# A change to a kernel

A Trainium2 kernel in raw Bass. Each change is traced through the code before it is run; then its result is given, and at the end why.

## The kernel

This version passes the check below. Parts that the changes do not touch are left out, as marked.

~~~python
from contextlib import ExitStack
import concourse.bass as bass
from concourse import mybir
from concourse.alu_op_type import AluOpType as ALU
F32 = mybir.dt.float32
BF16 = mybir.dt.bfloat16
F32R = mybir.dt.float32r
ACT = mybir.ActivationFunctionType
AX = mybir.AxisListType
P = 128
B, N, C = 16, 64, 256
L = 1601
H, D = 16, 16
KC = C // P
HH = H // KC
TILES = B * N // P
PAIRS = H // 2
LT = -(-L // P)
LAST = L - (LT - 1) * P
NC4 = 4
# ... lines 21 to 24 left out
CM = CH[:-1] + [LM - CO[-1]]
E, I, TOPK = 16, 176, 4
IS = 2 * I
MT = E * I // P
ST = -(-IS // P)
JT = MT + ST
LANES = 4
ROUND = 12582912.0
BIG = 3.0e38
LN_EPS, Q_EPS, GN_EPS = 1e-5, 1e-8, 1e-5
def perceiver_program(nc, x, ctx_t, mask, wq, wk_t, wv_t, wo, bq, bo_b, bv_b, w_qkvg, w_o, gnw_b, gnb_b,
                      gate_t, w_gu, w_dn, ident, half_sel, group_sel, fold_sel, cos_t, sin_t, decay, expand, bk, out):
    with ExitStack() as ctx:
        def sem(name):
            return ctx.enter_context(nc.semaphore(name))
        def sb(stack, name, shape, dt=F32):
            return stack.enter_context(nc.sbuf_tensor(name, shape, dt))
        events = {}
        def ev(name):
            if name not in events:
                events[name] = sem(name)
            return events[name]
        def need(e, name, t):
            e.wait_ge(ev(name), t + 1)
        def hold(e):
            e.nop(nofuse=True)
        bank_s = [ctx.enter_context(nc.psum_tensor(f"scores{n}", [P, 512], F32)) for n in range(3)]
        bank_t = [ctx.enter_context(nc.psum_tensor(f"turned{n}", [P, 512], F32)) for n in range(2)]
        bank_x = ctx.enter_context(nc.psum_tensor("kv_proj", [P, 512], F32))
        bank_c = ctx.enter_context(nc.psum_tensor("chain", [P, 512], F32))
        bank_o = ctx.enter_context(nc.psum_tensor("attn_out", [P, 512], F32))
        ident_f = sb(ctx, "ident_f", [P, P])
        ident_b = sb(ctx, "ident_b", [P, P], BF16)
        o_all = sb(ctx, "o_all", [P, TILES, C])
        qt_all = sb(ctx, "qt_all", [P, KC, TILES * P])
        wo_qt = sb(ctx, "wo_qt", [P, KC, C], BF16)
        swo_b = sb(ctx, "swo_b", [P, C])
        half = sb(ctx, "half", [P, HH])
# ... lines 63 to 75 stand in the diff
            bks = sb(ph, "bks", [P, KC])
            s_wkv, s_wsp = sem("wkv_loaded"), sem("wkv_split")
            s_raw = [sem(f"ctx_loaded{n}") for n in range(2)]
            s_hi, s_split = sem("ctx_high"), sem("ctx_split")
            s_mk = [sem(f"mask_loaded{s}") for s in range(2)]
            s_k, s_v = sem("k_item_done"), sem("v_item_done")
            s_khi, s_klo, s_vo = sem("keys_high"), sem("keys_low"), sem("values_out")
            s_sc = sem("scores_done")
            s_ttr = sem("scores_masked")
            s_nm = sem("neg_max_ready")
            s_exp = sem("exp_done")
            s_t = sem("turned")
            s_ta, s_td = sem("turned_out_act"), sem("turned_out_dve")
            s_pv = sem("pv_done")
            s_oc = sem("attn_out_copied")
            s_om, s_ot = sem("attn_out_masked"), sem("attn_out_heads")
            s_otk, s_rc, s_tok = sem("attn_tokens"), sem("sums_inverted"), sem("attn_tokens_out")
            s_qm, s_qh, s_qb = sem("queries_masked_done"), sem("queries_high"), sem("queries_set")
            LASTI = TILES - 1
            SLOTS = 2 * PAIRS
            VN = -(-LT // 2)
            VC = [-(-min((c + 1) * CT, LT) // 2) if c < NC4 - 1 else VN for c in range(NC4)]
            def after(e, s, n):
                if not (isinstance(n, int) and n <= 0):
                    e.wait_ge(s, n)
            def load(sp, b, c):
                if not (isinstance(b, int) and b == 0 and c < 2):
                    sp.wait_ge(s_split, 4 * b + c - 1)
                sp.dma_start(raw[c % 2][:, :, 0:CM[c]],
                             ctx_t[b].rearrange("(k p) l -> p k l", p=P)[:, :, CO[c]:CO[c] + CM[c]]).then_inc(s_raw[c % 2], 16)
            def load_mask(sp, b, s):
                for j in range(2):
                    sp.dma_start(mk[s][j * N:(j + 1) * N, :], mask[b]).then_inc(s_mk[s], 16)
            def split(pool, b, c):
                n = 4 * b + c
                pool.wait_ge(s_raw[c % 2], 16 * (2 * b + c // 2 + 1))
                if not (isinstance(b, int) and b == 0):
                    pool.wait_ge(s_k, 8 * b - 3 + c)
                    pool.wait_ge(s_v, VN * b - VN + VC[c])
# ... lines 115 to 117 left out
                pool.tensor_tensor(cx[c][:, 1], raw[c % 2][:, :, 0:CM[c]], cx[c][:, 0].bitcast(F32),
                                   ALU.subtract).then_inc(s_split, 1)
# ... lines 120 to 168 left out
            with ExitStack() as first:
# ... lines 170 to 184 left out
                def lane_sb(name, shape, dt=F32):
                    return [sb(first, f"{name}{a}", shape, dt) for a in lanes]
# ... lines 187 to 245 left out
                    def link(ins):
                        done[0] += 1
                        ins.then_inc(s_wdve, 1)
                        dve.wait_ge(s_wdve, done[0])
# ... lines 250 to 274 left out
                        def each(instruction, after=None, name=None):
                            for a in lanes:
                                if n[0]:
                                    dve.wait_ge(s_link[a], LINKS * r + n[0])
                                if after:
                                    need(dve, after, LANES * r + a)
                                hold(dve)
                                instruction(a).then_inc(ev(name) if name else s_link[a], 1)
                            if not name:
                                n[0] += 1
# ... lines 285 to 320 left out
                def _(pe):
                    pe.wait_ge(ev("w_int_ready"), 1)
                    for m in range(2):
# ... lines 324 to 327 left out
                        mm.then_inc(ev("w_turned"), 1)
# ... lines 329 to 333 left out
                    with pe.Fori(0, TILES // LANES) as r:
                        for a in lanes:
# ... lines 336 to 340 left out
                            mm.then_inc(ev("q_int_turned"), 1)
                        for a in lanes:
                            need(pe, "q_xit_ready", LANES * r + a)
                            for k in range(KC):
                                mm = pe.matmul(bank_q[a][:, 0:C], xit[a][:, k, :], wq_qt[:, k, :],
                                               start=(k == 0), stop=(k == KC - 1))
                            mm.then_inc(ev("q_proj_done"), 1)
                        for a in lanes:
                            need(pe, "q_tok_ready", LANES * r + a)
                            for j in range(KC):
                                mm = pe.transpose(bank_q[a][:, j * P:(j + 1) * P], qtok[a][:, j * P:(j + 1) * P], ident_f[:, :])
                            mm.then_inc(ev("q_turned"), 1)
                        need(pe, "q_set", LANES * r + LANES - 1)
                    pe.wait_ge(s_wsp, 2)
                    for n in range(8):
# ... lines 356 to 358 left out
                        if n < VN:
                            if n:
                                pe.wait_ge(s_vo, n)
# ... lines 362 to 366 left out
            sums = [sb(ph, f"sums{s}", [P, PAIRS]) for s in range(2)]
            rtok = sb(ph, "rtok", [P, 2, PAIRS])
            oc = [sb(ph, f"out_copied{m}", [P, 4, 2, N]) for m in range(KC)]
            om = sb(ph, "out_masked", [P, 4, 2, N])
# ... lines 371 to 387 stand in the diff
                    pool.wait_ge(s_oc, 4 * hs + 4)
                    after(pool, s_ot, hs)
                    hold(pool)
                    pool.tensor_tensor(om[:, :, :, :], oc[m][:, :, :, :],
                                       group[:, :].unsqueeze(1).unsqueeze(3).to_broadcast([P, 4, 2, N]),
                                       ALU.mult).then_inc(s_om, 1)
                    pool.wait_ge(s_om, hs + 1)
                    hold(pool)
                    pool.tensor_tensor(ot[s][:, 4 * m:4 * m + 4, :], om[:, :, 0, :], om[:, :, 1, :], ALU.add).then_inc(s_ot, 1)
                def tile(i, first, last):
                    for h in range(4):
                        hs, s, m = 4 * i + h, h // 2, h % 2
# ... lines 400 to 405 stand in the diff
                            for c in range(NC4):
# ... lines 407 to 417 stand in the diff
                    hs, m, s = 4 * i + h, h % 2, (h // 2) % 2
                    if m == 0 and c == 0:
                        pe.wait_ge(s_qb, 2 * i + h // 2 + 1)
                    pe.wait_ge(s_klo, 4 * hs + c + 1)
                    cols = slice(CO[c], CO[c] + CM[c])
                    for k, (z, keys_part) in enumerate(((0, kh), (1, kh), (0, kl))):
                        for j in range(4):
# ... lines 425 to 427 left out
                            mm = pe.matmul(bank_4[j][:, 0:CM[c]], qb[s][r, m, z].rearrange("p h n -> p (h n)"),
                                           keys_part[r, m, cols], start=(k == 0), stop=(k == 2))
                            if k == 2:
                                mm.then_inc(s_sc, 1)
                def turn(i, u, g):
                    n = SLOTS * i + u
                    if g == 0:
                        pe.wait_ge(s_exp, n + 1)
                        after(pe, s_ta, 3 * n - 1)
                    elif g == 1:
                        after(pe, s_ta, 3 * n)
                    elif g == 2:
                        pe.wait_ge(s_ta, 3 * n + 1)
                    else:
                        pe.wait_ge(s_td, n + 1)
                    for q, lt in enumerate(range(4 * g, min(4 * g + 4, LT))):
                        rows = LAST if lt == LT - 1 else P
                        mm = pe.transpose(bank_t[g % 2][0:rows, q * P:(q + 1) * P],
                                          sm[(u // 4) % 2][u % 4][:, lt * P:lt * P + rows], ident_f[:, :])
                    mm.then_inc(s_t, 1)
                def pv(n, u, b, project):
# ... lines 449 to 451 left out
                    if u % PAIRS == 0:
                        pe.wait_ge(s_vo, VN * b + VN)
                    if project:
                        pe.wait_ge(s_klo, 10 + n)
                    else:
                        pe.wait_ge(s_oc, n - 1)
                        if u == PAIRS - 1:
# ... lines 459 to 464 stand in the diff
                        z = lt % 4
                        mm = pe.matmul(bank[32 * z:32 * z + 32, 0:P], vt[s][0:rows, lt, m * P + 32 * j:m * P + 32 * j + 32],
                                       pt[u % 2][0:rows, lt, :], start=(lt < 4), stop=(lt >= LT - 4), skip_group_check=True)
                    mm.then_inc(s_pv, 1)
                def tokens(b, s, bank):
# ... lines 470 to 474 left out
                    for h in range(2):
                        mm = pe.matmul(bank[r, C + PAIRS * h:C + PAIRS * (h + 1)], ident_f[:, h * N:(h + 1) * N], sums[s][:, :],
                                       start=True, stop=True)
                    mm.then_inc(s_otk, 1)
                def tile(i, first, last):
                    for u in range(SLOTS):
                        n = SLOTS * i + u
                        h, j = u // 4, u % 4
                        b = 2 * i + u // PAIRS
                        project = not (last and h >= 2)
                        valued = u % PAIRS > 0 and not (last and u >= PAIRS)
                        turn(i, u, 0)
                        turn(i, u, 1)
                        if project:
                            if u % PAIRS == 1:
                                after(pe, s_oc, n - 2)
                            else:
# ... lines 492 to 497 stand in the diff
                                pe.wait_ge(s_klo, 9)
                            after(pe, s_oc, n - 1)
                            values(pe, u % PAIRS - 1, bank_v[(u + 1) % 2])
                        turn(i, u, 2)
                        turn(i, u, 3)
                        if u % PAIRS == 4 and not (first and u == 4):
                            if valued:
                                pe.wait_ge(s_vo, VN * (b + 1) + u % PAIRS)
# ... lines 506 to 511 stand in the diff
                        if not (first and u == 0):
                            pv(n - 1, u - 1 if u else SLOTS - 1, 2 * i + (u - 1) // PAIRS, project)
                for c in range(NC4):
                    scores(0, 0, c)
                scores(0, 1, 0)
                tile(0, True, False)
                with pe.Fori(1, LASTI) as i:
                    tile(i, False, False)
                tile(LASTI, False, True)
# ... lines 521 to 526 stand in the diff
                    ii, uu = (i, u) if u < SLOTS else (i + 1, u - SLOTS)
                    h, j = uu // 4, uu % 4
                    s, m = h // 2, h % 2
                    act.wait_ge(s_nm, 4 * ii + h + 1)
# ... lines 531 to 533 left out
                def turned_out(i, u, g):
# ... lines 535 to 539 left out
                    act.activation(pt[u % 2][0:rows, 4 * g:4 * g + k, :],
                                   bank_t[g % 2][0:rows, 0:k * P].rearrange("p (t n) -> p t n", t=k), ACT.Copy).then_inc(s_ta, 1)
                def out_copied(n, u):
                    m, j = (u // 4) % 2, u % 4
                    act.wait_ge(s_pv, n + 1)
                    act.activation(oc[m][:, j, :, :].rearrange("p h n -> p (h n)"), bank_v[(u + 1) % 2][:, 0:P],
                                   ACT.Copy).then_inc(s_oc, 1)
                def tile(i, first, last):
                    for u in range(SLOTS):
                        n = SLOTS * i + u
                        h, j = u // 4, u % 4
                        b = 2 * i + u // PAIRS
                        project = not (last and h >= 2)
                        valued = u % PAIRS > 0 and not (last and u >= PAIRS)
                        if not (first and u < 2):
                            uo = (u - 2) % SLOTS
                            if uo % 4 == 0:
                                after(act, s_om, 4 * i + (u - 2) // 4 - 1)
                            out_copied(n - 2, uo)
                        early = j != 3 and not (last and u + 1 >= SLOTS)
                        late = j == 3 and not (last and u + 1 >= SLOTS)
                        if early:
                            exp(i, u + 1)
                        turned_out(i, u, 0)
                        if late:
                            exp(i, u + 1)
                        if project:
                            keys_high(act, 4 * (h % 2) + j, 9 + n, bank_v[u % 2])
                        if valued:
# ... lines 569 to 574 stand in the diff
                    tile(i, False, False)
# ... lines 576 to 581 stand in the diff
                    hs, m, s = 4 * i + h, h % 2, (h // 2) % 2
                    if c == 0 and m == 0:
                        dve.wait_ge(s_mk[s], 32 * (i + h // 4) + 32)
                        hold(dve)
                    for j in range(4):
# ... lines 587 to 590 left out
                        dve.tensor_tensor_reduce(
                            out=sm[m][j][:, CO[c]:CO[c] + CH[c]], in0=bank_4[j][:, 0:CH[c]],
                            in1=mk[s][:, CO[c]:CO[c] + CH[c]], scale=-1.0, scalar=BIG, op0=ALU.add, op1=ALU.min,
                            accum_out=nmax[:, m, j, c:c + 1]).then_inc(s_ttr, 1)
                    if c == NC4 - 1:
                        dve.wait_ge(s_ttr, 16 * hs + 16)
                        after(dve, s_exp, 4 * hs - 4)
                        hold(dve)
                        dve.tensor_reduce(nmin[:, m, :], nmax[:, m, :, :], AX.X, ALU.min).then_inc(s_nm, 1)
# ... lines 600 to 605 left out
                def tokens_out(b, t, s, bank):
                    r = slice(s * N, (s + 1) * N)
                    dve.wait_ge(s_otk, b + 1)
                    dve.reciprocal(rtok[r, :, :].rearrange("p h a -> p (h a)"), bank[r, C:C + 2 * PAIRS]).then_inc(s_rc, 1)
                    dve.wait_ge(s_rc, b + 1)
                    hold(dve)
                    dve.tensor_tensor(o_all[r, bass.ds(t, 1), :].rearrange("p t (a h d) -> p (t a) h d", a=PAIRS, d=D),
                                      bank[r, 0:C].rearrange("p (a h d) -> p a h d", a=PAIRS, d=D),
                                      rtok[r, :, :].rearrange("p h a -> p a h").unsqueeze(3)
                                      .to_broadcast([N, PAIRS, 2, D]), ALU.mult).then_inc(s_tok, 1)
                def tile(i, first, last):
                    for u in range(SLOTS):
                        n = SLOTS * i + u
                        h, j = u // 4, u % 4
                        turned_out(i, u)
                        if not (last and h >= 2):
                            keys_low(dve, 4 * (h % 2) + j, 9 + n, bank_v[u % 2])
                        if u % PAIRS == 4 and not (first and u == 4):
                            b = 2 * i + u // PAIRS - 1
                            tokens_out(b, i if u > PAIRS else i - 1, 1 - u // PAIRS, bank_v[(u + 1) % 2])
# ... lines 626 to 631 stand in the diff
                tile(0, True, False)
                with dve.Fori(1, LASTI) as i:
# ... lines 634 to 645 stand in the diff
        comb = sb(keep, "comb", [3 * E, TILES * P], BF16)
        wex = sb(keep, "expand", [3 * E, MT, P], BF16)
        mx = sb(keep, "route_max", [P, TILES])
        es = sb(keep, "route_exp", [P, TILES, E])
# ... lines 650 to 660 left out
        s_wex, s_wl = sem("expand_loaded"), [sem(f"expert_w{n}") for n in range(2)]
        s_guh, s_gu, s_dh, s_dp = sem("wgu_high"), sem("wgu_split"), sem("wdn_high"), sem("wdn_split")
        s_ud, s_dn = sem("up_mm"), sem("down_done")
        def load_weights(sp, j, b):
            if not (isinstance(j, int) and j < 2):
                sp.wait_ge(s_dp, j - 1)
            sp.dma_start(wgu[b][:, :, :, :], w_gu[j]).then_inc(s_wl[b], 16)
            sp.dma_start(wdn[b][:, :], w_dn[j]).then_inc(s_wl[b], 16)
        def split_weights(pool, j, b, r):
# ... lines 670 to 676 left out
            pool.tensor_tensor(wgu_p[b][:, 1], wgu[b][:, :, :, :], wgu_p[b][:, 0].bitcast(F32), ALU.subtract).then_inc(s_gu, 1)
# ... lines 678 to 682 left out
            pool.tensor_tensor(wdn_p[b][:, 1], wdn[b][:, :], wdn_p[b][:, 0].bitcast(F32), ALU.subtract).then_inc(s_dp, 1)
        with ExitStack() as ph:
            lanes = range(TILES)
            def lane_sb(name, shape, dt=F32, n=TILES):
                return [sb(ph, f"{name}{a}", shape, dt) for a in range(n)]
            def flat(ap):
                return ap.rearrange("p h d -> p (h d)")
            def halves(ap):
# ... lines 691 to 719 stand in the diff
            ht, x3s = rqt, rkt
            rqb = lane_sb("ret_q_blocks", [P, KC, 2, HH, N], n=2)
            ret = lane_sb("ret_scores", [P, KC, HH * N], n=2)
            gs = lane_sb("gate", [P, C])
            sc = lane_sb("o_scales", [P, 4])
            stats = lane_sb("ln_stats", [P, 6])
            mv = lane_sb("ln_mean_var", [P, 2])
            rstd = lane_sb("ln_rstd", [P, 2])
# ... lines 728 to 747 stand in the diff
            def spread_heads(e, a, m, s):
                q = rqt[a][:, m, s * N:(s + 1) * N].unsqueeze(1).to_broadcast([P, HH, N])
                return e.tensor_tensor(rqb[a % 2][:, m, s], q, half[:, :].unsqueeze(2).to_broadcast([P, HH, N]), ALU.mult)
            @blk.gpsimd
            def _(pool):
                def root(name, on, dst, src, eps):
                    for a in on:
                        need(pool, name, a)
                        hold(pool)
                        pool.tensor_scalar(src(a), src(a), eps, None, ALU.add).then_inc(ev(name + "_eps"), 1)
# ... lines 758 to 768 stand in the diff
                    pool.tensor_tensor(gs[a][:, :], gs[a][:, :], gnw[:, :], ALU.mult).then_inc(ev("gate_wb"), 1)
                def spread_lane(a):
                    need(pool, "rq_ready", a)
                    if a >= 2:
# ... lines 773 to 778 left out
                for k in range(1, TILES + 2):
                    if k + 1 < TILES:
                        spread_lane(k + 1)
                    if k >= 2:
                        root("gn", [k - 2], lambda a: gst[a][:, 2, :], lambda a: gst[a][:, 1, :], GN_EPS)
                root("ln3", lanes, lambda a: rstd[a][:, 1:2], lambda a: mv[a][:, 1:2], LN_EPS)
                for j in range(2):
# ... lines 786 to 792 stand in the diff
                        if n[a]:
                            dve.wait_ge(s_step[a], n[a])
                        if after:
                            need(dve, after, a)
                        instruction(a).then_inc(ev(name) if name else s_step[a], 1)
                        if not name:
# ... lines 799 to 822 stand in the diff
                    zs, zo = slice(8 * z, 8 * z + 8), slice(8 - 8 * z, 16 - 8 * z)
                    return dve.tensor_tensor(rb[a][:, :, zs].rearrange("p (a h) d -> p a h d", a=2), qk(a)[:, :, :, zo],
                                             sint[:, :, zs].unsqueeze(2).to_broadcast([P, 2, H, D // 2]), ALU.mult)
                for one in range(0, TILES, 2):
                    on = [one, one + 1]
                    each(lambda a: dve.tensor_tensor(ra[a][:, :, :].rearrange("p (a h) d -> p a h d", a=2), qk(a),
                                                     cost[:, :, :].unsqueeze(2).to_broadcast([P, 2, H, D]), ALU.mult),
                         after="qk_done", on=on)
# ... lines 831 to 837 left out
                def head_stats(a):
                    on = [a]
                    each(lambda a: dve.tensor_reduce(gst[a][:, 0, :], heads(bank_a[a][:, 0:C]), AX.X, ALU.add),
                         after="yr_done", on=on)
# ... lines 842 to 865 left out
                each(lambda a: dve.tensor_tensor(yc[a][:, :, :], yc[a][:, :, :], by_head(gst[a][:, 2, :]), ALU.mult),
                     after="gn_root")
                each(lambda a: dve.tensor_tensor(flat(yc[a][:, :, :]), flat(yc[a][:, :, :]), gs[a][:, :], ALU.mult),
                     after="gate_wb")
                each(lambda a: dve.tensor_tensor(flat(yc[a][:, :, :]), flat(yc[a][:, :, :]), gb[a][:, :], ALU.add),
                     name="h_ready")
                each(lambda a: dve.tensor_tensor(o_all[:, a, :], o_all[:, a, :], bank_a[a][:, 0:C], ALU.add),
                     after="wo_done")
                norm(lambda a: o_all[:, a, :], "ln3", 1, "xn3_ready")
                for a in lanes:
                    need(dve, "x3h_ready", a)
                    dve.tensor_tensor(x3l[:, :, bass.ds(a * P, P)], x3s[a][:, :, :], x3h[:, :, bass.ds(a * P, P)].bitcast(F32),
                                      ALU.subtract).then_inc(ev("x3l_ready"), 1)
            @blk.scalar
            def _(act):
                def each(after, dst, src, func, done, on=lanes):
# ... lines 882 to 889 stand in the diff
                        each("qk_turned", lambda a: flat(rkt[a][:, :, :]), lambda a: bank_a[a][:, C:2 * C], ACT.Copy, "rk_ready", [k])
                    if k:
                        each("vg_done", lambda a: rv[a][:, :], lambda a: bank_a[a][:, 0:C], ACT.Copy, "rv_ready", [k - 1])
                        each("vg_done", lambda a: gs[a][:, :], lambda a: bank_a[a][:, C:2 * C], ACT.Silu, "gate_ready", [k - 1])
                each("h_turned", lambda a: flat(ht[a][:, :, :]), lambda a: bank_a[a][:, 0:C], ACT.Copy, "ht_ready")
                each("xn3_turned", lambda a: flat(x3s[a][:, :, :]), lambda a: bank_a[a][:, 0:C], ACT.Copy, "x3s_ready")
                for a in lanes:
                    need(act, "x3s_ready", a)
                    act.activation(x3h[:, :, bass.ds((a) * P, P)], x3s[a][:, :, :],
                                   ACT.Copy).then_inc(ev("x3h_ready"), 1)
            @blk.tensor
            def _(pe):
                def turn(after, src, ident, bank, done):
                    for a in lanes:
                        need(pe, after, a)
                        for k in range(KC):
                            mm = pe.transpose(bank(a)[:, k * P:(k + 1) * P], src(a)[:, k * P:(k + 1) * P], ident)
# ... lines 907 to 920 stand in the diff
                        rot = flat(ra[k][:, :, :])
                        for c in range(2 * KC):
                            mm = pe.transpose(bank_a[k][:, c * P:(c + 1) * P], rot[:, c * P:(c + 1) * P], ident_f[:, :])
                        mm.then_inc(ev("qk_turned"), 1)
                    if k:
                        project("rk_ready", lambda a: bank_a[a][:, :], xnt, lambda c: wr[:, c, 2 * C:4 * C], "vg_done", [k - 1])
                def ret_scores(a, m):
# ... lines 928 to 933 left out
                    for s in range(2):
                        mm = pe.matmul(bank_a[a][s * N:(s + 1) * N, :], rkt[a][:, m, s * N:(s + 1) * N],
                                       flat(rqb[a % 2][:, m, s]), start=True, stop=True)
                    mm.then_inc(ev(f"ret_done{m}"), 1)
                def ret_values(a):
                    need(pe, "ret_ready1", a)
                    need(pe, "rv_ready", a)
                    for h in range(H):
                        for s in range(2):
                            mm = pe.matmul(bank_a[a][s * N:(s + 1) * N, h * D:(h + 1) * D],
                                           ret[a % 2][s * N:(s + 1) * N, h // HH, (h % HH) * N:(h % HH + 1) * N],
                                           rv[a][s * N:(s + 1) * N, h * D:(h + 1) * D], start=True, stop=True)
                    mm.then_inc(ev("yr_done"), 1)
# ... lines 947 to 1093 left out
                def link(ins):
                    done[0] += 1
                    ins.then_inc(s_rt, 1)
                    dve.wait_ge(s_rt, done[0])
# ... lines 1098 to 1138 left out
    half = (p[:, None] // D == np.arange(HH)[None]).astype(f)
# ... lines 1140 to 1144 left out
    scale = xscale[None, :] ** (pos[:, None] / f(64))
    inv_freq = f(1.0) / f(10000.0) ** (np.arange(hd, dtype=f) / f(hd))
    sinu = pos[:, None] * inv_freq[None, :]
    cos_t = np.zeros((P, 2, D), f)
    sin_t = np.zeros((P, 2, D), f)
    for a, sc in enumerate((scale, f(1.0) / scale)):
# ... lines 1151 to 1157 left out
    decay = np.where(n >= m, gammas[None, :, None] ** np.maximum(n - m, 0).astype(f), 0.0).astype(f)
    rows = np.arange(MT * P)
    expand = np.zeros((3 * E, MT * P), f)
    for part in range(3):
        for e in range(E):
            expand[part * E + e] = rows // I == e
    expand = expand.reshape(3 * E, MT, P).astype(np.uint16) * np.uint16(0x3F80)
# ... lines 1165 to 1190 left out
        w_qkvg=np.concatenate([heads(g["L0_attn_W_Q"], True), heads(g["L0_attn_W_K"], True),
                               heads(g["L0_attn_W_V"], False), g["L0_attn_W_G"]], 1),
        w_o=g["L0_attn_W_O"], gnw_b=row(g["L0_attn_gn_weight"]), gnb_b=row(g["L0_attn_gn_bias"]),
        gate_t=g["L0_ffn_gate_w"].T, w_gu=np.stack([w_g, w_u], 2), w_dn=w_d,
# ... lines 1195 to 1203 left out
~~~

## The check

Each version is built for the chip and then run in the instruction-level simulator with its race detector on. The run must end, and the outputs must be finite and agree with the reference within bounds. A version can fail by a data race, a semaphore race, a deadlock, NaN or inf, wrong values, a read of memory that it has not written, or a refusal by the build. The simulator fills memory that was never written with NaN and refuses most reads of bytes that still belong to an earlier tile.

## Change 1, to the kernel above

~~~diff
--- before.py
+++ after.py
@@ -63,13 +63,23 @@
         fold = sb(ctx, "fold", [P, 2 * D])
         group = sb(ctx, "group", [P, 2])
         half_exp = sb(ctx, "power", [P, H])
+        values0 = sb(ctx, "values0", [P, LT, C])
+        mask0 = sb(ctx, "mask0", [P, L])
+        wr = values0[:, 0:4 * KC, :].rearrange("p (k z) c -> p k (z c)", k=KC)
+        dec = values0[:, 4 * KC:4 * KC + 4, :].rearrange("p z (h n) -> p (z h) n", n=N)
+        wor = mask0[:, 0:KC * C].rearrange("p (k n) -> p k n", k=KC)
+        gnw, gnb = mask0[:, 2 * C:3 * C], mask0[:, 3 * C:4 * C]
+        gw = mask0[:, 4 * C:4 * C + KC * E].rearrange("p (k n) -> p k n", k=KC)
+        cost = mask0[:, 5 * C:5 * C + 2 * D].rearrange("p (a d) -> p a d", a=2)
+        sint = mask0[:, 5 * C + 2 * D:5 * C + 4 * D].rearrange("p (a d) -> p a d", a=2)
+        s_ld = sem("chain_loaded")
         with ExitStack() as ph:
             raw = [sb(ph, f"ctx_raw{n}", [P, KC, CM[3]]) for n in range(2)]
             cx = [sb(ph, f"ctx_parts{c}", [P, 2, KC, CM[c]], F32R) for c in range(NC4)]
-            mk = [sb(ph, f"mask{s}", [P, L]) for s in range(2)]
+            mk = [mask0, sb(ph, "mask1", [P, L])]
             kh = sb(ph, "keys_hi", [P, KC, LM], F32R)
             kl = sb(ph, "keys_lo", [P, KC, LM], F32R)
-            vt = [sb(ph, f"values{s}", [P, LT, C]) for s in range(2)]
+            vt = [values0, sb(ph, "values1", [P, LT, C])]
             qb = [sb(ph, f"queries{s}", [P, KC, 2, 2, N], F32R) for s in range(2)]
             qm = sb(ph, "queries_masked", [P, KC, 2, N])
             w_kv = sb(ph, "w_kv", [P, 2, 2, KC, C], F32R)
@@ -371,17 +381,122 @@
             ot = [sb(ph, f"out_heads{s}", [P, PAIRS, N]) for s in range(2)]
             bank_4 = [bank_s[0], bank_s[1], bank_s[2], bank_o]
             bank_v = [bank_x, bank_c]
+            xs = sb(ph, "x_tile", [P, C])
+            bo = sb(ph, "bo", [P, C])
+            bv = sb(ph, "bv", [P, C])
+            oi = sb(ph, "o_int", [P, C], BF16)
+            oqt = sb(ph, "o_int_t", [P, KC, P], BF16)
+            fs = sb(ph, "front_scales", [P, 4])
+            fst = sb(ph, "front_stats", [P, 6])
+            fmv = sb(ph, "front_mean_var", [P, 2])
+            frs = sb(ph, "front_rstd", [P, 2])
+            s_bvo, s_xl, s_xb = sem("biases_loaded"), sem("x_tile_loaded"), sem("x_bias_added")
+            s_fd, s_oi, s_oqt, s_y = sem("front_dve"), sem("o_int_ready"), sem("o_int_t_ready"), sem("y_copied")
+            s_mv, s_fe, s_rs, s_xn, s_xnt = (sem("front_moments"), sem("front_var_eps"), sem("front_rstd_ready"), sem("xn2_ready"),
+                                             sem("xn2_t_ready"))
+            s_ft = sem("front_mm")
+            def o_tile(t):
+                return o_all[:, bass.ds(t, 1), :].rearrange("p t c -> p (t c)")
+            def front_pe(pe, t, step, bank):
+                if step == 0:
+                    pe.wait_ge(s_oi, t + 1)
+                    hold(pe)
+                    for k in range(KC):
+                        mm = pe.transpose(bank[:, :].bitcast(BF16)[:, k * P:(k + 1) * P], oi[:, k * P:(k + 1) * P], ident_b[:, :])
+                elif step == 1:
+                    pe.wait_ge(s_oqt, t + 1)
+                    for k in range(KC):
+                        mm = pe.matmul(bank[:, 0:C], oqt[:, k, :], wo_qt[:, k, :], start=(k == 0), stop=(k == KC - 1))
+                else:
+                    pe.wait_ge(s_xn, t + 1)
+                    for k in range(KC):
+                        mm = pe.transpose(bank[:, k * P:(k + 1) * P], xs[:, k * P:(k + 1) * P], ident_f[:, :])
+                mm.then_inc(s_ft, 1)
+            def front_act(act, t, step, bank):
+                act.wait_ge(s_ft, 3 * t + step + 1)
+                if step == 0:
+                    act.activation(oqt[:, :, :].rearrange("p k n -> p (k n)"), bank[:, :].bitcast(BF16)[:, 0:C], ACT.Copy).then_inc(s_oqt, 1)
+                elif step == 1:
+                    hold(act)
+                    act.activation(o_tile(t), bank[:, 0:C], ACT.Identity, scale=fs[:, 1:2]).then_inc(s_y, 1)
+                else:
+                    act.wait_ge(s_qb, 2 * t + 2)
+                    hold(act)
+                    act.activation(qt_all[:, :, bass.ds(t * P, P)], bank[:, 0:C].rearrange("p (k n) -> p k n", k=KC),
+                                   ACT.Copy).then_inc(s_xnt, 1)
+            def front_dve(dve, t, part):
+                def link(k, ins):
+                    ins.then_inc(s_fd, 1)
+                    dve.wait_ge(s_fd, 9 * t + k)
+                    hold(dve)
+                o = o_tile(t)
+                if part == 0:
+                    if isinstance(t, int) and t == 0:
+                        dve.wait_ge(s_bvo, 32)
+                    dve.wait_ge(s_tok, 2 * t + 2)
+                    hold(dve)
+                    link(1, dve.tensor_tensor(o, o, bv[:, :], ALU.add))
+                    link(2, dve.tensor_reduce(fs[:, 0:1], o, AX.X, ALU.max, apply_absolute_value=True))
+                    link(3, dve.tensor_scalar(fs[:, 1:2], fs[:, 0:1], 1.0 / 127.0, Q_EPS, ALU.mult, ALU.max))
+                    link(4, dve.reciprocal(fs[:, 2:3], fs[:, 1:2]))
+                elif part == 1:
+                    link(5, dve.tensor_scalar(o, o, fs[:, 2:3], 127.0, ALU.mult, ALU.min))
+                    link(6, dve.tensor_scalar(o, o, -127.0, ROUND, ALU.max, ALU.add))
+                    dve.tensor_scalar(oi[:, :], o, -ROUND, None, ALU.add).then_inc(s_oi, 1)
+                elif part == 2:
+                    dve.wait_ge(s_y, t + 1)
+                    hold(dve)
+                    link(7, dve.tensor_tensor(o, o, swo_b[:, :], ALU.mult))
+                    dve.wait_ge(s_xb, t + 1)
+                    hold(dve)
+                    link(8, dve.tensor_tensor(o, o, xs[:, :], ALU.add))
+                    link(9, dve.bn_stats(fst[:, :], o))
+                    dve.bn_aggr(fmv[:, :], fst[:, :]).then_inc(s_mv, 1)
+                else:
+                    dve.wait_ge(s_rs, t + 1)
+                    hold(dve)
+                    dve.tensor_scalar(xs[:, :], o, fmv[:, 0:1], frs[:, 1:2], ALU.subtract, ALU.mult).then_inc(s_xn, 1)
+            def front_pool(pool, t, part):
+                if part == 0:
+                    pool.wait_ge(s_xl, 16 * t + 16)
+                    hold(pool)
+                    pool.tensor_tensor(xs[:, :], xs[:, :], bo[:, :], ALU.add).then_inc(s_xb, 1)
+                else:
+                    pool.wait_ge(s_mv, t + 1)
+                    hold(pool)
+                    pool.tensor_scalar(frs[:, 0:1], fmv[:, 1:2], LN_EPS, None, ALU.add).then_inc(s_fe, 1)
+                    pool.wait_ge(s_fe, t + 1)
+                    hold(pool)
+                    pool.tensor_tensor(frs[:, 1:2], frs[:, 0:1], half_exp[:, 0:1], ALU.pow).then_inc(s_rs, 1)
+            def load_x(sp, t):
+                if not (isinstance(t, int) and t == 0):
+                    sp.wait_ge(s_ft, 3 * t)
+                sp.dma_start(xs[:, :], x[bass.ds(t * P, P), :]).then_inc(s_xl, 16)
             blk = ph.enter_context(nc.Block())
             @blk.sync
             def _(sp):
-                for c in range(2, NC4):
-                    load(sp, 1, c)
-                with sp.Fori(0, LASTI) as i:
+                def tile(i):
                     for s in range(2):
                         for c in range(NC4):
                             load(sp, 2 * i + 2 + s, c)
                         sp.wait_ge(s_ttr, 32 * (2 * i + s + 1))
                         load_mask(sp, 2 * i + 2 + s, s)
+                for c in range(2, NC4):
+                    load(sp, 1, c)
+                sp.dma_start(bv[:, :], bv_b).then_inc(s_bvo, 16)
+                sp.dma_start(bo[:, :], bo_b).then_inc(s_bvo, 16)
+                load_x(sp, 0)
+                tile(0)
+                with sp.Fori(1, LASTI) as i:
+                    tile(i)
+                    load_x(sp, i)
+                sp.wait_ge(s_pv, SLOTS * LASTI + PAIRS)
+                sp.wait_ge(s_ttr, 32 * (B - 1))
+                for dst, src in ((wr, w_qkvg), (wor, w_o), (gw, gate_t)):
+                    sp.dma_start(dst, src.rearrange("(k p) n -> p k n", p=P)).then_inc(s_ld, 16)
+                for dst, src in ((gnw, gnw_b), (gnb, gnb_b), (cost, cos_t), (sint, sin_t), (dec, decay)):
+                    sp.dma_start(dst, src).then_inc(s_ld, 16)
+                load_x(sp, LASTI)
             @blk.gpsimd
             def _(pool):
                 def heads_out(hs, s, m):
@@ -400,6 +515,10 @@
                         b = 2 * i + s
                         if m == 0 and not (last and s == 1):
                             spread(pool, b + 1, 1 - s)
+                        if h == 0 and not first:
+                            front_pool(pool, i - 1, 0)
+                        if h == 3 and not first:
+                            front_pool(pool, i - 1, 1)
                         if not (first and h == 0):
                             heads_out(hs - 1, ((h - 1) // 2) % 2, 1 - m)
                         if m == 1 and not last:
@@ -407,11 +526,14 @@
                                 split(pool, b + 2, c)
                 for c in range(NC4):
                     split(pool, 1, c)
+                pool.wait_ge(s_bvo, 32)
                 tile(0, True, False)
                 with pool.Fori(1, LASTI) as i:
                     tile(i, False, False)
                 tile(LASTI, False, True)
                 heads_out(4 * LASTI + 3, 1, 1)
+                front_pool(pool, LASTI, 0)
+                front_pool(pool, LASTI, 1)
             @blk.tensor
             def _(pe):
                 def scores(i, h, c):
@@ -459,6 +581,12 @@
                             pe.wait_ge(s_vo, VN * B)
                         elif u == PAIRS + 4:
                             pe.wait_ge(s_tok, B - 1)
+                        elif u == PAIRS:
+                            pe.wait_ge(s_oqt, LASTI)
+                        elif u == PAIRS + 2:
+                            pe.wait_ge(s_y, LASTI)
+                        elif u == SLOTS - 1:
+                            pe.wait_ge(s_xnt, LASTI)
                     bank = bank_v[(u + 1) % 2]
                     for lt in range(LT):
                         rows = LAST if lt == LT - 1 else P
@@ -492,6 +620,12 @@
                                 pe.wait_ge(s_vo, VN * (b + 1) + max(u % PAIRS - 1, 0))
                             if u % PAIRS == 5 and not (first and u == 5):
                                 pe.wait_ge(s_tok, b)
+                            if u == 9 and not first:
+                                pe.wait_ge(s_oqt, i)
+                            if u == 11 and not first:
+                                pe.wait_ge(s_y, i)
+                            if u == 0 and not first:
+                                after(pe, s_xnt, i - 1)
                             keys(pe, 2 * i + (h + 2) // 2, 4 * (h % 2) + j, bank_v[u % 2])
                         if valued:
                             if first and u == 1:
@@ -506,6 +640,12 @@
                             else:
                                 pe.wait_ge(s_oc, n - 1)
                             tokens(b - 1, 1 - u // PAIRS, bank_v[(u + 1) % 2])
+                        if u in (8, 10, 15) and not first:
+                            if valued:
+                                pe.wait_ge(s_vo, VN * (b + 1) + u % PAIRS)
+                            else:
+                                pe.wait_ge(s_oc, n - 1)
+                            front_pe(pe, i - 1, {8: 0, 10: 1, 15: 2}[u], bank_v[(u + 1) % 2])
                         hh, c = (h + 2, 0) if j == 3 else (h + 1, j + 1)
                         if not (last and hh > 3):
                             scores(i, hh, c)
@@ -521,6 +661,9 @@
                 pv(SLOTS * TILES - 1, SLOTS - 1, B - 1, False)
                 pe.wait_ge(s_oc, SLOTS * TILES - 1)
                 tokens(B - 1, 1, bank_v[1])
+                pe.wait_ge(s_oc, SLOTS * TILES)
+                for step in range(3):
+                    front_pe(pe, LASTI, step, bank_v[0])
             @blk.scalar
             def _(act):
                 def exp(i, u):
@@ -569,6 +712,8 @@
                             values_out(act, 1 - u // PAIRS, u % PAIRS - 1, VN * (b + 1) + u % PAIRS, bank_v[(u + 1) % 2])
                         turned_out(i, u, 2)
                         turned_out(i, u, 3)
+                        if u in (8, 10, 15) and not first:
+                            front_act(act, i - 1, {8: 0, 10: 1, 15: 2}[u], bank_v[(u + 1) % 2])
                 exp(0, 0)
                 tile(0, True, False)
                 with act.Fori(1, LASTI) as i:
@@ -576,6 +721,8 @@
                 tile(LASTI, False, True)
                 for n in (SLOTS * TILES - 2, SLOTS * TILES - 1):
                     out_copied(n, n % SLOTS)
+                for step in range(3):
+                    front_act(act, LASTI, step, bank_v[0])
             @blk.vector
             def _(dve):
                 def masked(i, h, c):
@@ -626,6 +773,8 @@
                         hh, c = (h + 2, 0) if j == 3 else (h + 1, j + 1)
                         if not (last and hh > 3):
                             masked(i, hh, c)
+                        if u in (4, 5, 11, 13) and not first:
+                            front_dve(dve, i - 1, {4: 0, 5: 1, 11: 2, 13: 3}[u])
                 for c in range(NC4):
                     masked(0, 0, c)
                 masked(0, 1, 0)
@@ -634,12 +783,14 @@
                     tile(i, False, False)
                 tile(LASTI, False, True)
                 tokens_out(B - 1, LASTI, 1, bank_v[1])
+                for part in range(4):
+                    front_dve(dve, LASTI, part)
         chain_and_experts(nc, ctx, sb, sem, ev, need, hold, bank_s, bank_t, bank_x, bank_c, bank_o, ident_f, ident_b,
-                          o_all, half, half_exp, wo_qt, swo_b, x, bo_b, bv_b, w_qkvg, w_o, gnw_b, gnb_b, gate_t,
-                          w_gu, w_dn, cos_t, sin_t, decay, expand, out)
+                          o_all, half, half_exp, qt_all, wr, wor, gw, gnw, gnb, cost, sint, dec, s_ld,
+                          w_gu, w_dn, expand, out)
 def chain_and_experts(nc, ctx, sb, sem, ev, need, hold, bank_s, bank_t, bank_x, bank_c, bank_o, ident_f, ident_b,
-                      o_all, half, half_exp, wo_qt, swo_b, x, bo_b, bv_b, w_qkvg, w_o, gnw_b, gnb_b, gate_t,
-                      w_gu, w_dn, cos_t, sin_t, decay, expand, out):
+                      o_all, half, half_exp, qt_all, wr, wor, gw, gnw, gnb, cost, sint, dec, s_ld,
+                      w_gu, w_dn, expand, out):
     with ExitStack() as keep:
         x3h = sb(keep, "x3_high", [P, KC, TILES * P], F32R)
         x3l = sb(keep, "x3_low", [P, KC, TILES * P], F32R)
@@ -691,29 +842,14 @@
                 return ap.rearrange("p (k n) -> p k n", k=KC)
             def heads(ap):
                 return ap.rearrange("p (h d) -> p h d", d=D)
-            bo = sb(ph, "bo", [P, C])
-            bv = sb(ph, "bv", [P, C])
-            wr = sb(ph, "wr", [P, KC, 4 * C])
-            wor = sb(ph, "wor", [P, KC, C])
-            gnw = sb(ph, "gnw", [P, C])
-            gnb = sb(ph, "gnb", [P, C])
-            gw = sb(ph, "gw", [P, KC, E])
-            cost = sb(ph, "cost", [P, 2, D])
-            sint = sb(ph, "sint", [P, 2, D])
-            dec = sb(ph, "dec", [P, H, N])
             oc = lane_sb("work", [P, C])
             xn = oc
             yc = [heads(b[:, :]) for b in oc]
-            x_t = lane_sb("work_t", [P, C])
-            oi = [b[:, 0:P].bitcast(BF16) for b in x_t]
-            oqt = [halves(b[:, P:C].bitcast(BF16)) for b in x_t]
-            xnt = [halves(b[:, :]) for b in x_t]
-            xb = sb(ph, "xb_ret_v", [P, TILES, C])
-            rv = [xb[:, a, :] for a in lanes]
+            xnt = [qt_all[:, :, a * P:(a + 1) * P] for a in lanes]
+            rv = lane_sb("ret_v", [P, C])
             ra = lane_sb("rotated", [P, 2 * H, D])
             rb = lane_sb("rot_sin", [P, 2 * H, D])
             ysq = [b[:, 0:H, :] for b in ra]
-            oq = [flat(b[:, 0:H, :]) for b in rb]
             gb = [flat(b[:, H:2 * H, :]) for b in rb]
             rqt = lane_sb("ret_q_t", [P, KC, P])
             rkt = lane_sb("ret_k_t", [P, KC, P])
@@ -728,20 +864,10 @@
             gst = lane_sb("gn_stats", [P, 4, H])
             LANE_C = 3
             bank_a = [bank_t[0], bank_t[1], bank_x, bank_c, bank_s[0], bank_s[1], bank_s[2], bank_o]
-            s_bv, s_xb, s_ld = sem("bv_loaded"), sem("xb_loaded"), sem("chain_loaded")
             s_step = [sem(f"chain_dve{a}") for a in lanes]
             blk = ph.enter_context(nc.Block())
             @blk.sync
             def _(sp):
-                sp.dma_start(bv[:, :], bv_b).then_inc(s_bv, 16)
-                sp.dma_start(bo[:, :], bo_b).then_inc(s_xb, 16)
-                sp.dma_start(xb[:, :, :], x.rearrange("(t p) c -> p t c", p=P)).then_inc(s_xb, 16)
-                for dst, src in ((gnw, gnw_b), (gnb, gnb_b)):
-                    sp.dma_start(dst[:, :], src).then_inc(s_ld, 16)
-                for dst, src in ((wr, w_qkvg), (wor, w_o), (gw, gate_t)):
-                    sp.dma_start(dst[:, :, :], src.rearrange("(k p) n -> p k n", p=P)).then_inc(s_ld, 16)
-                for dst, src in ((cost, cos_t), (sint, sin_t), (dec, decay)):
-                    sp.dma_start(dst[:, :, :], src).then_inc(s_ld, 16)
                 sp.dma_start(wex[:, :, :], expand.bitcast(BF16)).then_inc(s_wex, 16)
                 for j in range(2):
                     load_weights(sp, j, j)
@@ -758,11 +884,6 @@
                         need(pool, name + "_eps", a)
                         pool.tensor_tensor(dst(a), src(a), half_exp[:, 0:dst(a).shape[1]], ALU.pow)\
                             .then_inc(ev(name + "_root"), 1)
-                pool.wait_ge(s_xb, 32)
-                pool.tensor_tensor(xb[:, :, :], xb[:, :, :], bo[:, :].unsqueeze(1).to_broadcast([P, TILES, C]),
-                                   ALU.add).then_inc(ev("xb_ready"), 1)
-                pool.wait_ge(s_ld, 16 * 8)
-                root("ln2", lanes, lambda a: rstd[a][:, 0:1], lambda a: mv[a][:, 1:2], LN_EPS)
                 def gate_terms(a):
                     need(pool, "gate_ready", a)
                     pool.tensor_tensor(gb[a][:, :], gs[a][:, :], gnb[:, :], ALU.mult)
@@ -786,7 +907,6 @@
                     split_weights(pool, j, j, 0)
             @blk.vector
             def _(dve):
-                dve.wait_ge(s_bv, 16)
                 n = [0] * TILES
                 def each(instruction, after=None, name=None, on=lanes):
                     for a in on:
@@ -799,24 +919,11 @@
                             n[a] += 1
                 def by_head(ap):
                     return ap.unsqueeze(2).to_broadcast([P, H, D])
-                each(lambda a: dve.tensor_tensor(oc[a][:, :], o_all[:, a, :], bv[:, :], ALU.add))
-                each(lambda a: dve.tensor_reduce(sc[a][:, 0:1], oc[a][:, :], AX.X, ALU.max, apply_absolute_value=True))
-                each(lambda a: dve.tensor_scalar(sc[a][:, 1:2], sc[a][:, 0:1], 1.0 / 127.0, Q_EPS, ALU.mult, ALU.max))
-                each(lambda a: dve.reciprocal(sc[a][:, 2:3], sc[a][:, 1:2]))
-                each(lambda a: dve.tensor_scalar(oc[a][:, :], oc[a][:, :], sc[a][:, 2:3], 127.0, ALU.mult, ALU.min))
-                each(lambda a: dve.tensor_scalar(oq[a][:, :], oc[a][:, :], -127.0, ROUND, ALU.max, ALU.add))
-                each(lambda a: dve.tensor_scalar(oi[a][:, :], oq[a][:, :], -ROUND, None, ALU.add), name="oi_ready")
-                each(lambda a: dve.scalar_tensor_tensor(oq[a][:, :], bank_a[a][:, 0:C], sc[a][:, 1:2], swo_b[:, :],
-                                                        ALU.mult, ALU.mult), after="y_done")
-                dve.wait_ge(ev("xb_ready"), 1)
-                each(lambda a: dve.tensor_tensor(o_all[:, a, :], oq[a][:, :], xb[:, a, :], ALU.add))
                 def norm(src, name, col, done):
                     each(lambda a: dve.bn_stats(stats[a][:, :], src(a)))
                     each(lambda a: dve.bn_aggr(mv[a][:, :], stats[a][:, :]), name=name)
                     each(lambda a: dve.tensor_scalar(xn[a][:, :], src(a), mv[a][:, 0:1], rstd[a][:, col:col + 1],
                                                      ALU.subtract, ALU.mult), after=name + "_root", name=done)
-                norm(lambda a: o_all[:, a, :], "ln2", 0, "xn2_ready")
-                dve.wait_ge(s_ld, 16 * 8)
                 def qk(a):
                     return bank_a[a][:, :].rearrange("p (a h d) -> p a h d", a=2, d=D)
                 def sin_part(a, z):
@@ -882,8 +989,6 @@
                     for a in on:
                         need(act, after, a)
                         act.activation(dst(a), src(a), func).then_inc(ev(done), 1)
-                each("oi_turned", lambda a: flat(oqt[a][:, :, :]), lambda a: bank_a[a][:, :].bitcast(BF16)[:, 0:C], ACT.Copy, "oqt_ready")
-                each("xn2_turned", lambda a: flat(xnt[a][:, :, :]), lambda a: bank_a[a][:, 0:C], ACT.Copy, "xnt_ready")
                 for k in range(TILES + 1):
                     if k < TILES:
                         each("qk_turned", lambda a: flat(rqt[a][:, :, :]), lambda a: bank_a[a][:, 0:C], ACT.Copy, "rq_ready", [k])
@@ -907,14 +1012,13 @@
                         mm.then_inc(ev(done), 1)
                 def project(after, dst, lhs, rhs, done, on=lanes):
                     for a in on:
-                        need(pe, after, a)
+                        if after:
+                            need(pe, after, a)
                         for k in range(KC):
                             mm = pe.matmul(dst(a), lhs[a][:, k, :], rhs(k), start=(k == 0), stop=(k == KC - 1))
                         mm.then_inc(ev(done), 1)
-                turn("oi_ready", lambda a: oi[a], ident_b[:, :], lambda a: bank_a[a][:, :].bitcast(BF16), "oi_turned")
-                project("oqt_ready", lambda a: bank_a[a][:, 0:C], oqt, lambda k: wo_qt[:, k, :], "y_done")
-                turn("xn2_ready", lambda a: xn[a], ident_f[:, :], lambda a: bank_a[a], "xn2_turned")
-                project("xnt_ready", lambda a: bank_a[a][:, :], xnt, lambda k: wr[:, k, 0:2 * C], "qk_done")
+                pe.wait_ge(s_ld, 16 * 8)
+                project(None, lambda a: bank_a[a][:, :], xnt, lambda k: wr[:, k, 0:2 * C], "qk_done")
                 for k in range(TILES + 1):
                     if k < TILES:
                         need(pe, "qk_rot", k)
~~~

### Trace

1. The hunks in order, with TILES = 8, LASTI = 7, SLOTS = 16, PAIRS = 8, LT = 13, VN = 7.
- 63: `values0` and `mask0` move to `ctx`, with chain operands as views and `s_ld`; `vt[0]` and `mk[0]` become these.
- 371: front buffers `xs, bo, bv, oi, oqt, fs, fst, fmv, frs`, 13 semaphores and helpers; SP peels tile 0, loads x and then the chain operands.
- 400/407: Pool runs `front_pool(i-1)` at h = 0 and 3, with a wait on `s_bvo`.
- 459/492/506/521: PE runs `front_pe` at u = 8, 10, 15, new bank waits, a tail.
- 569/576: ACT parts. 626/634: DVE parts at u = 4, 5, 11, 13 and a tail.
- 691 to the end: chain buffers, waits and its front removed; `xnt` reads `qt_all`; only PE waits `s_ld`.

2. View shapes. `values0` has 13 rows of 256. `wr` takes rows 0..7 as [P,2,1024] = [P,KC,4C]. `dec` takes rows 8..11 as [P,16,64]. In `mask0`: `wor` 0..511, `gnw` 512..767, `gnb` 768..1023, `gw` 1024..1055, `cost` 1280..1311, `sint` 1312..1343. All lie below 1601 and none overlap.

3. Does the SP load overwrite live values or a live mask? The last even batch is 14, slots n = 112..119 of tile 7. The wait `s_pv >= 16*7+8 = 120` covers pv 119, and PE had waited `s_vo` at VN*b+VN before batch 14's pv. Batch 15 belongs to the other buffer (pv's choice of `s` is a left-out line). Each hs gives 16 `s_ttr` increments, so batches 0..14 end at 480 = 32*(B-1). Both are exact. Mask 14, the last into `mask0`, was awaited by DVE on `s_mk` before those increments.

4. Who orders `s_ld` for readers other than PE? Eight DMAs give 128, and PE waits 128 before its first chain matmul. DVE reads `cost` with `after="qk_done"`, which PE raises after that wait, and `sint` follows in the same DVE stream. Pool reads `gnb` and `gnw` after `gate_ready`, raised by ACT after `vg_done`. The full DMA count followed by a PE increment carries the order. The exact place where `dec` is read is left out.

5. DVE and `bv`. The guard `if isinstance(t, int) and t == 0: dve.wait_ge(s_bvo, 32)` never fires: tile 0 skips the front, and `t = i-1` is symbolic in the loop. Is `bv` read unordered? Pool executes `pool.wait_ge(s_bvo, 32)` before `tile(0)`, whose spread of batch 1 raises `s_qb` to 2. PE waits `s_qb, 2*i+h//2+1` = 2 for scores(0,2,0), issued in tile 0, before the tokens of tile 1. DVE's `tokens_out` waits `s_otk` from those tokens just before part 0. The chain DMA, Pool, PE, DVE therefore exists and `bv` is safe, as is Pool's own read of `bo`.

6. PSUM at u = 8 (`bank_v[1]`). Slot 7's pv is evacuated by `out_copied(n-2)` in slot 8; `valued` is false, so PE waits `s_oc, n-1`. Step 0 writes there and ACT reads it, raising `s_oqt` to i. The next writer is keys at u = 9, which waits `s_oqt, i`. At u = 10 PE waits `s_vo, VN*(b+1)+2`, then writes bank 1; keys at u = 11 waits `s_y, i`. At u = 15 PE waits +7 and writes bank 0; keys at u = 0 of the next tile waits `s_xnt, i-1`. For i = 1 that is 0, since no front(-1) exists; for i = 2 it is 1.

7. Last tile, u >= 8: no keys, so pv is the next writer. `pv` with u = 8 waits `s_oqt, 7`, u = 10 waits `s_y, 7`, u = 15 waits `s_xnt, 7`. Each matches front(6). In the tail, pv 127 sits in bank 0; `s_oc >= 128` precedes step 0, while tokens use bank 1 after 127. Step 1 waits `s_oqt`, 8, and step 2 waits `s_xn`, which follows DVE's wait on `s_y`. No two engines meet in one bank.

8. Front counts. DVE links are k = 1..4, 5..6, 7..9, nine per tile, matching `9*t+k`. `s_ft` gets 3 per tile, matching `3*t+step+1`. At slot 4 of tile i, `tokens_out(2i-1)` brings `s_tok` to 2i = 2t+2.

9. Reuse of the single-copy buffers. `xs`: `load_x(t)` waits `s_ft, 3t`, after the transposes of t-1, which followed DVE's `s_xn`. `oi`: DVE has waited `s_y` of t-1 before rewriting. `oqt`: ACT has seen `s_ft` 3t before writing. `fs`: ACT's read ends with `s_y`. `fmv` and `frs`: DVE waited `s_rs` before the next `bn_aggr`, and Pool's next write follows the next `s_mv`. Each in-place DVE step has a semaphore wait behind it, as the Trainium skill's VectorE page demands of same-engine read-after-write.

10. `qt_all` is overwritten with normalised x in tile t's columns. Could spread still read the queries? ACT waits `s_qb, 2*t+2`, both batches of that tile spread. Later spreads read other columns. The body of spread is left out.

11. Cycle search. SP reaches `load_x(i)` at the end of its tile i and waits `s_ft, 3i`, PE slot 15 of tile i. Its next load, batch 2i+4 c = 0, anyway needs `s_split` 8i+15, whose split waits `s_k` 16i+23, that is slot 14. Pool at h = 0 of tile i needs x(i-1), issued after slot 15 of tile i-1, and Pool's splits of batch 2i+1 are in its previous tile. Fine so far.
Pool at h = 3 waits `s_mv` (DVE slot 11); before it come heads_out(4i+1), needing `s_oc` 16i+8, ACT slot 9. DVE slot 13 waits `s_rs`. PE slot 15 waits `s_xn`. ACT slot 14 needs `s_om` 4i+2, done at Pool h = 2. Does DVE slot 11 wait on anything later? It needs `s_y` from ACT slot 10, which needs PE step 1, placed before PE's scores of slot 10. All arrows point backward in slot order.
Tail: SP gets `s_pv` 120, `s_ttr` 480, `s_ft` 21, all inside tile 7; x(7) gives `s_xl` 128, and Pool waits 16*7+16 = 128.

12. Operand legality. Pool touches only SBUF. The bf16 transposes write a bf16 view of PSUM, unit step, even length, 4-byte aligned, a form the Trainium skill's PSUM page says lands correctly. ACT reads bf16 from PSUM and takes `fs[:, 1:2]` as fp32 scale. The step 1 matmul is bf16 on bf16.

13. Space in the attention phase, bytes per partition, left-out sizes inferred and LM taken near 1602: raw 7200, cx 25632, masks 12808, kh/kl 25632, values 26624, qb 4096, qm 1024, w_kv 8192, eight sm 51232, pt 13312, oc 4096, om 2048, ot 4096, o_all 8192, qt_all 8192, wo_qt and swo_b 2048, idents 768: 205192. New: 3072 + 1024 + 56 = 4152, giving 209344; small statistics add under 1 KB. The limit is about 208 KiB, so at most about 3 KB should remain, though `sm` and `pt` are allocated out of sight. The chain loses about 26 KB of tiles (x_t, wr, dec and others) against 19.7 KB retained.

14. Arithmetic. The old `(y*sc)*swo + (x+bo)` is now ACT scale, then `swo_b`, then `xs`; the same product order. Clamp, ROUND, eps and pow are as before. `project(None)` reads `qt_all` across the block end, as the chain already reads `o_all`.

15. Weighing. No fault was found on the printed lines. The riskiest access is DVE's read of `bv` with its own wait dead, closed by `pool.wait_ge(s_bvo, 32)` through `s_qb` and `s_otk`; next is the reuse of `bank_v`, closed by the `s_oqt`, `s_y` and `s_xnt` waits. The remaining doubt is the space total and the left-out lines. A pass is forecast.

Verdict before the run: it passes the check (chance of passing: 86 in 100).

### Result

The version passed the check.

## Why change 1 passed

A near version failed with a data race:

~~~text
PsumBankConflict: PSUM bank conflict (core 0): PE WRITE(kv_proj) and the earlier Activation READ(kv_proj) both use PSUM bank 5, partitions 0-31, and nothing orders them: the earlier instruction is Activation instruction #923 and engine PE is only synchronized with Activation instructions through #922.
Prior Instruction I-6092 : ACT Activation out=[dt.float32@qt_all_set+768:[[2048, 128], [1024, 2], [1, 128]]] in=[dt.float32@kv_proj_set:[[512, 128], [1, 256]], 0, 1, 0] func=ActivationFunctionType.Copy  update:S[xn2_t_ready]++1
[cut]
~~~

From that version to this one:

~~~diff
--- before.py
+++ after.py
@@ -582,4 +582,10 @@
                         elif u == PAIRS + 4:
                             pe.wait_ge(s_tok, B - 1)
+                        elif u == PAIRS:
+                            pe.wait_ge(s_oqt, LASTI)
+                        elif u == PAIRS + 2:
+                            pe.wait_ge(s_y, LASTI)
+                        elif u == SLOTS - 1:
+                            pe.wait_ge(s_xnt, LASTI)
                     bank = bank_v[(u + 1) % 2]
                     for lt in range(LT):
@@ -656,4 +662,5 @@
                 pe.wait_ge(s_oc, SLOTS * TILES - 1)
                 tokens(B - 1, 1, bank_v[1])
+                pe.wait_ge(s_oc, SLOTS * TILES)
                 for step in range(3):
                     front_pe(pe, LASTI, step, bank_v[0])
~~~

The easiest place to break was the last tile's second half, where no `keys` call reuses the shared chain banks. In earlier tiles `keys` waits `s_oqt`, `s_y` or `s_xnt` before overwriting what `front_act` reads. With `project` false, the next writer is `pv`, whose `pe.wait_ge(s_oc, n - 1)` is met by an attention copy that ACT issues before that `front_act`.

The near version lacked the three front waits. Its message shows ACT reading `kv_proj` into `qt_all+768`, and 768 = 6 * 128, so this is front tile 6, step 2, at u = 15 on `bank_v[0]`. The message does not name the exact PE write. It is likely pv 127, also in `bank_v[0]`, which waited `s_oc` 126 but nothing from that last ACT read. `pe.wait_ge(s_xnt, LASTI)` needs 7, which tile 6's read supplies. `s_oqt` and `s_y` ask for 7 in the same way at u = 8 and 10, but there `turn(i, u, 2)` of the next slot already waits for a later ACT instruction (`s_ta`, `3 * n + 1`) before that `pv`.

The tail's `pe.wait_ge(s_oc, SLOTS * TILES)` asks for ACT's copy of pv 127 before the last front transposes, an order that `tokens` already brought through `s_ot`, since Pool's last `heads_out` waits `s_oc` 128. No run shows its effect alone. The rule is in the message and the Trainium skill's PSUM page: two engines' accesses to one bank and quadrant must be ordered.

On a chip. No chip run of this version is shown, and a pass in the simulator leaves that open.

The trace in hindsight. The forecast was right. Step 7 decided it, matching all three added `pv` waits to front(6) and noting the tail's 128. Step 6 is loosely worded where it says "Slot 7's pv is evacuated by out_copied(n-2) in slot 8": `uo` is 6 there, so what is evacuated is pv 6, which PE issues in its slot 7 and which is the one in `bank_v[1]`; pv 7 goes to `bank_v[0]`. The bank conclusion stands. Step 3's choice of values buffer, step 10's body of spread and step 13's unseen allocations rested on left-out lines. The pass settles for the simulated build that space sufficed and that the dead `s_bvo` guard caused no reported race.

To carry over. When work is slipped into idle slots of shared PSUM banks, find the next writer of each bank separately for the loop, the last tile and the tail, since a skipped call takes its wait with it, and check that the replacement writer waits for the new reader.
